# A change to a kernel

A Trainium2 kernel in Tile. Each change is traced through the code before it is run; then its result is given, and at the end why.

## The kernel

This version passes the check below. Parts that the changes do not touch are left out, as marked.

~~~python
import math
from contextlib import ExitStack
import numpy as np
import concourse.bass as bass
import concourse.tile as tile
from concourse import mybir
from concourse.masks import make_identity
F32 = mybir.dt.float32
I32 = mybir.dt.int32
U32 = mybir.dt.uint32
AF = mybir.ActivationFunctionType
ALU = mybir.AluOpType
AX = mybir.AxisListType
PSUM = bass.MemoryType.PSUM
DRAM = bass.MemoryType.DRAM
B = 16
S = 112
D = 256
T = B * S
SK = 375
CK = 125
NCH = SK // CK
G4 = 4
NG = B // G4
GC = G4 * S
NEG = -1.0e30
ALL_OFFSETS = list(range(41)) + [128, 96, 384]
OFFS = list(range(40, -1, -1)) + [96]
OFF_ROWS = [ALL_OFFSETS.index(o) for o in OFFS]
NOFF = len(OFFS)
PAD = 96
SKW = 152
class Kern:
    def __init__(self, ctx, tc, ins):
        self.tc, self.nc, self.ins = tc, tc.nc, ins
        nc = self.nc
        self.const = ctx.enter_context(tc.tile_pool(name="const", bufs=1))
        self.ps_pool = ctx.enter_context(tc.tile_pool(name="ps", bufs=8, space=PSUM))
        self.w_pool = ctx.enter_context(tc.tile_pool(name="w", bufs=6))
        self.bc_pool = ctx.enter_context(tc.tile_pool(name="bc", bufs=4))
        self.res_pool = ctx.enter_context(tc.tile_pool(name="res", bufs=1))
        self.dram = ctx.enter_context(tc.tile_pool(name="dram", bufs=1, space=DRAM))
# ... lines 43 to 56 left out
    def bank(self, name):
        return self.ps_pool.tile([128, 512], F32, tag="bank", name=name)
    def weight(self, name, k, n, src=None):
        t = self.w_pool.tile([128, 2048], F32, tag="w", name=f"w_{name}")
        v = t[:, : k * n].rearrange("p (k n) -> p k n", k=k)
        self.nc.sync.dma_start(out=v, in_=self.ins[name] if src is None else src)
        return v
    def brow(self, name, n=D):
        t = self.bc_pool.tile([128, 512], F32, tag="bc", name=f"bc_{name}")
# ... lines 66 to 70 left out
    def col(self, name):
        a, n = COL_AT[name]
        return self.cols_sb[:, a : a + n]
    def shp(self, name):
        a, n = SHAPE_AT[name]
        return self.shape_sb[:, a : a + n]
    def ev(self, out, in_):
        self.n_ev += 1
        if self.n_ev % 2:
            self.nc.vector.tensor_copy(out, in_)
        else:
            self.nc.scalar.copy(out, in_)
    def ev_affine(self, out, in_, scale, bias):
        self.n_ev += 1
        if self.n_ev % 2:
            self.nc.vector.tensor_scalar(out, in_, scale, bias, ALU.mult, ALU.add)
        else:
            self.nc.scalar.activation(out, in_, AF.Identity, bias=bias, scale=scale)
    def transpose(self, out, in_):
        k = in_.shape[0]
        self.nc.tensor.transpose(out, in_, self.ident[:k, :k])
    def mm(self, out, pairs):
        n = len(pairs)
        for i, (l, r) in enumerate(pairs):
            self.nc.tensor.matmul(out, lhsT=l, rhs=r, start=i == 0, stop=i == n - 1)
    def rstd(self, wk, var, eps, name):
        p, n = var.shape
# ... lines 98 to 102 left out
    def stats(self, wk, srcs, name):
        n, p = len(srcs), srcs[0].shape[0]
        st = wk.tile([128, 8, 6], F32, tag="bn_st", bufs=3, name=f"st_{name}")
        mv = wk.tile([128, 8, 2], F32, tag="bn_mv", bufs=3, name=f"mv_{name}")
        for i, s in enumerate(srcs):
            self.nc.vector.bn_stats(st[:p, i, :], s)
            self.nc.vector.bn_aggr(mv[:p, i, :], st[:p, i, :])
        return mv[:p, :n, :]
    def layer_norm(self, wk, src, name, xT=None, nat=None, g=None, b=None, store=None, bufs=2):
        for q in range(NG):
            self.ln_group(
                wk, src, q, name, None if xT is None else xT[:, :, q * GC : (q + 1) * GC],
                None if nat is None else nat[:, q * G4 : (q + 1) * G4, :], g, b, store, bufs,
            )
    def ln_group(self, wk, src, q, name, xT=None, nat=None, g=None, b=None, store=None, bufs=2):
        nc = self.nc
        bs = range(q * G4, (q + 1) * G4)
        mv = self.stats(wk, [src[:, i, :] for i in bs], f"{name}{q}")
        rs = self.rstd(wk, mv[:, :, 1], 1e-5, f"{name}{q}")
        xn = nat
        if nat is None:
            xn = wk.tile([S, G4, D], F32, tag="ln_xn", bufs=bufs, name=f"xn_{name}{q}")
        for j, i in enumerate(bs):
            nc.vector.tensor_scalar(xn[:, j, :], src[:, i, :], mv[:, j, 0:1], rs[:, j : j + 1], ALU.subtract, ALU.mult)
        if store is not None:
            store(q, xn)
        if xT is None:
            return
        for kk in range(2):
            ps = self.bank(f"lnT_{name}{q}{kk}")
            for j in range(G4):
                self.transpose(ps[:, j * S : (j + 1) * S], xn[:, j, kk * 128 : (kk + 1) * 128])
            if g is None:
                self.ev(xT[:, kk, :], ps[:, :GC])
            else:
# ... lines 138 to 149 stand in the diff
    shape[axis] = n
# ... lines 151 to 262 stand in the diff
    sq = wk.tile([128, 16, 64], F32, tag="l2_sq", bufs=1, name=f"sq_{name}")
    for n in range(2):
        nc.scalar.activation(sq[:p, n * 8 : n * 8 + 8, :], banks[n][:p, :].rearrange("p (h d) -> p h d", h=8), AF.Square)
    ss = wk.tile([128, 16], F32, tag="l2_ss", bufs=3, name=f"ss_{name}")
    nc.vector.tensor_reduce(ss[:p], sq[:p], AX.X, ALU.add)
    nm = wk.tile([128, 16], F32, tag="l2_nm", bufs=3, name=f"nm_{name}")
    nc.gpsimd.tensor_tensor(nm[:p], ss[:p], K.phalf[:p], ALU.pow)
    nc.vector.tensor_scalar(nm[:p], nm[:p], 1e-12, None, ALU.max)
    nc.vector.reciprocal(nm[:p], nm[:p])
    for n in range(2):
        nc.vector.tensor_tensor(
            out[:, n * 8 : n * 8 + 8, :],
            banks[n][:p, :].rearrange("p (h d) -> p h d", h=8),
            bcast(nm[:p, n * 8 : n * 8 + 8], 2, 64),
            ALU.mult,
        )
def l0_xattn(K):
    nc, tc = K.nc, K.tc
    wq, wkk, wv = (K.weight(f"L0x_{n}", 2, 1024) for n in ("wq", "wk", "wv"))
    wo = K.weight("L0x_wo", 8, D)
    w1 = K.weight("L0x_w1", 2, 1024)
    w2 = K.weight("L0x_w2", 8, D)
    g1, b1, g2, b2 = (K.col(f"L0x_{n}") for n in ("ln1_g", "ln1_b", "ln2_g", "ln2_b"))
    bo_bc, bm_bc = K.brow("L0x_bo"), K.brow("L0x_b2")
    with tc.tile_pool(name="l0x", bufs=1) as w_all:
        Q = w_all.tile([S, B, D], F32, name="Q")
        x1 = w_all.tile([S, B, D], F32, name="x1")
        with tc.tile_pool(name="l0x_a", bufs=2) as wk:
            qnT = wk.tile([128, 2, T], F32, bufs=1, name="qnT")
# ... lines 292 to 294 left out
            K.layer_norm(wk, K.x, "l0xa", nat=Q)
            K.layer_norm(wk, Q, "l0xb", xT=qnT, g=g1, b=b1)
            for b in range(B):
                nc.gpsimd.tensor_tensor(x1[:, b, :], Q[:, b, :], bo_bc[:S, :], ALU.add)
            for b in range(B):
                cx = wk.tile([CK, NCH, D], F32, tag="cx", bufs=3, name=f"cx{b}")
                nc.sync.dma_start(out=cx, in_=K.ins["ctx"][b].rearrange("(c p) d -> p c d", p=CK))
                mv = K.stats(wk, [cx[:, c, :] for c in range(NCH)], f"cx{b}")
                rs = K.rstd(wk, mv[:, :, 1], 1e-5, f"cx{b}")
                for c in range(NCH):
                    nc.vector.tensor_scalar(cx[:, c, :], cx[:, c, :], mv[:, c, 0:1], rs[:, c : c + 1], ALU.subtract, ALU.mult)
# ... lines 306 to 311 left out
                kn, vn = [], []
# ... lines 313 to 319 left out
                    v = wk.tile([CK, 1024], F32, tag="vn", bufs=4, name=f"vn{b}{c}")
# ... lines 321 to 341 left out
                qT = wk.tile([128, 8, S], F32, tag="qT", name=f"qT{b}")
                oT = wk.tile([128, 8, S], F32, tag="oT", name=f"oT{b}")
# ... lines 344 to 356 left out
        with tc.tile_pool(name="l0x_m", bufs=2) as wk:
# ... lines 358 to 372 left out
def top2(K, wk, vals, name):
# ... lines 374 to 380 left out
    pr = wk.tile([S, 2], F32, tag="t2_pr", name=f"pr_{name}")
# ... lines 382 to 388 left out
def l0_ffn(K):
    nc, tc = K.nc, K.tc
    V = nc.vector
# ... lines 392 to 399 left out
    with tc.tile_pool(name="l0f", bufs=2) as wk, tc.tile_pool(name="l0f1", bufs=1) as w1:
        cst = w1.tile([128, K.ins["l0f_cols"].shape[1]], F32, name="cst")
        nc.sync.dma_start(out=cst, in_=K.ins["l0f_cols"])
        def shp(name):
            lo, n = L0F_AT[name]
            return cst[:, lo : lo + n]
# ... lines 406 to 424 left out
        for h in range(NH):
            X = wk.tile([128, M4, 32], F32, tag="X", bufs=1, name=f"X{h}")
            OH = wk.tile([64, 4, M4, 2], F32, tag="OH", bufs=1, name=f"OH{h}")
            P = wk.tile([128, M4, 2], F32, tag="P", bufs=1, name=f"P{h}")
            for g in range(2):
                q = 2 * h + g
                xT = wk.tile([128, 2, GC], F32, tag="xT", name=f"xT{q}")
# ... lines 432 to 434 left out
                for r in range(4):
                    eng = nc.sync if r % 2 else nc.scalar
# ... lines 437 to 442 left out
                idx, pr = top2(K, wk, lgs, f"u{q}")
# ... lines 444 to 496 left out
            for r in range(2):
                idx, pr = top2(K, wk, lgs[:, r, :], f"d{h}{r}")
# ... lines 499 to 540 left out
def l1_attn(K):
# ... lines 542 to 545 left out
    with tc.tile_pool(name="l1a", bufs=2) as wk, tc.tile_pool(name="l1a1", bufs=1) as w1:
# ... lines 547 to 549 left out
        xT = w1.tile([128, 2, T], F32, name="xT")
        h = w1.tile([128, B, S], F32, name="h")
        K.layer_norm(wk, K.x, "l1a", xT=xT)
        for q in range(NG):
# ... lines 554 to 564 left out
            hq = h[:, q * G4 : (q + 1) * G4, :].rearrange("p b s -> p (b s)")
            nc.vector.scalar_tensor_tensor(hq, ps[:, :GC], K.col("L1a_Bb"), s2, ALU.add, ALU.mult)
        k = 1
        while k < S:
            for q in range(NG):
                hq = h[:, q * G4 : (q + 1) * G4, :]
# ... lines 571 to 596 left out
    K.nc.sync.dma_start(out=t, in_=K.ins["ctxT"][:, :, b * SK : (b + 1) * SK])
# ... lines 598 to 600 left out
    K.nc.sync.dma_start(out=mi, in_=K.ins["mask"][b])
# ... lines 602 to 604 left out
def softmax_rows(K, wk, banks, scale, neg, name):
# ... lines 606 to 608 left out
    mx = wk.tile([S, n], F32, tag="sm_mx", bufs=3, name=f"mx_{name}")
    sm = wk.tile([S, n], F32, tag="sm_sm", bufs=3, name=f"sm_{name}")
    for i, ps in enumerate(banks):
        if neg is None:
            nc.vector.tensor_reduce(mx[:, i : i + 1], ps[:S, :SK], AX.X, ALU.max)
        else:
            nc.vector.tensor_tensor_reduce(
                out=e[:, i, :], in0=ps[:S, :SK], in1=neg, scale=1.0, scalar=-3.0e38,
                op0=ALU.add, op1=ALU.max, accum_out=mx[:, i : i + 1],
            )
    nc.vector.tensor_scalar(mx, mx, -scale, None, ALU.mult)
    for i, ps in enumerate(banks):
        src = ps[:S, :SK] if neg is None else e[:, i, :]
        nc.scalar.activation(e[:, i, :], src, AF.Exp, bias=mx[:, i : i + 1], scale=scale, accum_out=sm[:, i : i + 1])
    nc.vector.reciprocal(sm, sm)
    return e, sm
HROW = 16
def head16(ap):
    return ap.rearrange("p (h d) -> p h d", h=16)
def head_block(t, g):
    return t[:, 4 * g : 4 * g + 4, :].rearrange("p h d -> p (h d)")
def padded_tiles(K, pool, shape, name, behind=None):
    ts = [pool.tile(shape + [16, 32], F32, tag=f"{name}{i}", name=f"{name}{i}") for i in range(2)]
    for t in ts:
        K.nc.gpsimd.memset(t, 0.0)
        if behind is not None:
            at = (slice(None),) * (len(shape) + 1) + (slice(HROW, HROW + 1),)
            K.nc.gpsimd.memset(t[at], behind)
    return ts
def add_output_bias(K, wk, wo, bv, bo, name):
    bb = wk.tile([128, 2, S], F32, tag="bv_b", bufs=1, name=f"bvb_{name}")
    K.nc.vector.tensor_copy(bb, bcast(bv, 2, S))
    ps = K.bank(f"bo_{name}")
    K.mm(ps[:S, :D], [(bb[:, kk, :], wo[:, kk, :]) for kk in range(2)])
    K.nc.vector.tensor_tensor(bo[:S], bo[:S], ps[:S, :D], ALU.add)
    for b in range(B):
        K.nc.gpsimd.tensor_tensor(K.x[:, b, :], K.x[:, b, :], bo[:S], ALU.add)
def score_banks(K, qT, kT, g, name):
    banks = [K.bank(f"ha_s{name}{g}{j}") for j in range(4)]
    for j in range(4):
        at = slice(32 * j, 32 * j + 32)
        K.nc.tensor.matmul(banks[j][:S, :SK], lhsT=qT[at, g, :], rhs=kT[at, g, :], start=True, stop=True)
    return banks
def head_values(K, po, vp, eT, c, g):
    for j in range(4):
        K.nc.tensor.matmul(
# ... lines 655 to 667 stand in the diff
    on = wk.tile([S, D], F32, tag="hf_on", name=f"hon_{name}")
    nc.vector.tensor_tensor(head16(on), pv[:, :, :16], bcast(rs, 2, 16), ALU.mult)
    ps = K.bank(f"hf_t{name}")
    for kk in range(2):
        K.transpose(ps[:, kk * S : (kk + 1) * S], on[:, kk * 128 : (kk + 1) * 128])
    o2 = wk.tile([128, 2, S], F32, tag="hf_o2", name=f"ho2_{name}")
# ... lines 674 to 680 stand in the diff
    while live:
        for i in list(live):
            try:
                last[i] = next(gens[i])
            except StopIteration:
                live.remove(i)
    return last
def l1_xattn(K):
    nc, tc = K.nc, K.tc
    wq, wkk, wv = (K.weight(f"L1x_{n}", 2, D) for n in ("wq", "wk", "wv"))
    with tc.tile_pool(name="l1x", bufs=2) as wk:
        xT = wk.tile([128, 2, T], F32, bufs=1, name="xT")
        K.layer_norm(wk, K.x, "l1x", xT=xT)
        for q in range(NG):
            qT = wk.tile([128, 2, GC], F32, tag="qT", name=f"qT{q}")
            for m in range(2):
                ps = K.bank(f"l1x_q{q}{m}")
                K.mm(ps[:, :GC], [(wq[:, kk, m * 128 : (m + 1) * 128], xT[:, kk, q * GC : (q + 1) * GC]) for kk in range(2)])
                K.ev(qT[:, m, :], ps[:, :GC])
            for i in range(G4):
# ... lines 701 to 703 left out
                kT = wk.tile([128, 2, SK], F32, tag="kT", name=f"kT{b}")
                v = wk.tile([CK, NCH, D], F32, tag="v", name=f"v{b}")
                for m in range(2):
                    ps = K.bank(f"l1x_k{b}{m}")
                    K.mm(ps[:, :SK], [(wkk[:, kk, m * 128 : (m + 1) * 128], cT[:, kk, :]) for kk in range(2)])
                    K.ev(kT[:, m, :], ps[:, :SK])
                for c in range(NCH):
                    ps = K.bank(f"l1x_v{b}{c}")
                    K.mm(ps[:CK, :D], [(cT[:, kk, c * CK : (c + 1) * CK], wv[:, kk, :]) for kk in range(2)])
                    K.ev(v[:, c, :], ps[:CK, :D])
                ps = K.bank(f"l1x_s{b}")
                K.mm(ps[:S, :SK], [(qT[:, kk, i * S : (i + 1) * S], kT[:, kk, :]) for kk in range(2)])
# ... lines 716 to 720 left out
                K.ev(eT, ps[:CK, : NCH * S].rearrange("p (c s) -> p c s", c=NCH))
# ... lines 722 to 724 left out
class Sorted:
    def __init__(self, K, pool, E, name):
        self.K, self.E, self.name = K, E, name
        self.NT = (2 * T + E * 127) // 128
        self.xd = K.dram.tile([T, D], F32, name=f"{name}_xd")
        self.ys = K.dram.tile([self.NT * 128, D], F32, name=f"{name}_ys")
        self.shapes = pool.tile([128, K.ins["sort_cols"].shape[1]], F32, name=f"{name}_shapes")
        K.nc.sync.dma_start(out=self.shapes, in_=K.ins["sort_cols"])
    def shp(self, name):
        a, n = SORT_AT[name]
        return self.shapes[:, a : a + n]
    def store_rows(self, q, xn):
        self.K.nc.sync.dma_start(out=self.xd[q * GC : (q + 1) * GC, :].rearrange("(b s) d -> s b d", b=G4), in_=xn)
    def place(self, pool, tmp, i8, pr):
        K, E, NT, nm = self.K, self.E, self.NT, self.name
        V = K.nc.vector
        self.pr = pr
# ... lines 742 to 762 left out
        st = tmp.tile([128, E, 14], F32, name=f"{nm}_st")
# ... lines 764 to 775 left out
        V.tensor_tensor(te, bcast(en, 1, NT), bcast(self.shp("tiles")[:, :NT], 2, E), ALU.is_le)
# ... lines 777 to 797 left out
        V.tensor_tensor(ot, bcast(sm[:, 1, :], 2, NT), bcast(self.shp("tiles")[:S, :NT], 1, 2 * B), ALU.is_equal)
        V.tensor_tensor(ot, ot, bcast(self.shp("token")[:S, :], 2, NT), ALU.mult)
        op = tmp.tile([S, 2 * B, 128], F32, name=f"{nm}_op")
        V.tensor_tensor(op, bcast(sm[:, 3, :], 2, 128), bcast(self.shp("rows")[:S, :], 1, 2 * B), ALU.is_equal)
        ps = K.bank(f"{nm}_list")
# ... lines 803 to 811 left out
        K, nm = self.K, self.name
# ... lines 813 to 816 left out
        ps = K.bank(f"{nm}_xT{t}")
        for kk in range(2):
            K.transpose(ps[:, kk * 128 : (kk + 1) * 128], xr[:, kk * 128 : (kk + 1) * 128])
        xT = wk.tile([128, 2, 128], F32, tag="so_xT", bufs=3, name=f"{nm}_xT{t}")
        K.ev(xT.rearrange("p k s -> p (k s)"), ps[:, :256])
        return xT
    def store(self, wk, t, ps, bias=None):
# ... lines 824 to 828 left out
        self.K.nc.sync.dma_start(out=self.ys[t * 128 : (t + 1) * 128, :], in_=y)
    def add(self, wk):
        K = self.K
# ... lines 832 to 860 left out
def l1_ffn(K):
    nc, tc = K.nc, K.tc
    wg = K.weight("L1f_wg", 2, 17)
    with tc.tile_pool(name="l1f", bufs=2) as wk, tc.tile_pool(name="l1f1", bufs=1) as w1:
        so = Sorted(K, w1, 16, "l1f")
        xT = w1.tile([128, 2, T], F32, name="xT")
        K.layer_norm(wk, K.x, "l1f", xT=xT, store=so.store_rows)
        ps = K.bank("l1f_lg")
# ... lines 869 to 872 left out
        mx = w1.tile([S, B], F32, name="mx")
# ... lines 874 to 882 left out
        i8, pr = top2_weights(K, w1, gt, True, "l1f")
# ... lines 884 to 914 left out
def l2_attn(K):
# ... lines 916 to 919 left out
    with tc.tile_pool(name="l2a", bufs=2) as wk, tc.tile_pool(name="l2a1", bufs=1) as w1:
# ... lines 921 to 924 left out
        for i in range(2):
            lefts.append(w1.tile([64, GC], F32, tag=f"left{i}", name=f"left{i}"))
            nc.gpsimd.memset(lefts[i], 0.0)
            nc.gpsimd.memset(lefts[i][:8, :], 1.0)
            rights.append(w1.tile([64, G4, 8, S], F32, tag=f"right{i}", name=f"right{i}"))
# ... lines 930 to 932 left out
            frs.append(w1.tile([S, 8, 64], F32, tag=f"fr{i}", name=f"fr{i}"))
# ... lines 934 to 936 left out
        xT = w1.tile([128, 2, T], F32, name="xT")
        K.layer_norm(wk, K.x, "l2a", nat=nat, xT=xT)
        def scores(q):
# ... lines 940 to 952 left out
            mx = wk.tile([8, G4], F32, tag="mx", name=f"mx{q}")
# ... lines 954 to 961 left out
        def attend(b):
# ... lines 963 to 968 left out
            po = K.bank(f"l2a_o{b}")
# ... lines 970 to 977 left out
            oT = wk.tile([128, 4, S], F32, tag="oT", name=f"oT{b}")
# ... lines 979 to 986 left out
            on = wk.tile([S, D], F32, tag="on", name=f"on{b}")
# ... lines 988 to 1006 left out
        ahead = None
# ... lines 1008 to 1020 left out
def l2_xattn(K):
# ... lines 1022 to 1024 left out
    wo = K.weight("L2x_wo", 2, D)
    with tc.tile_pool(name="l2x", bufs=2) as wk, tc.tile_pool(name="l2x1", bufs=1) as w1:
        vps = padded_tiles(K, w1, [CK, NCH], "vp", behind=1.0)
        kps = padded_tiles(K, w1, [CK, NCH], "kp")
        qps = padded_tiles(K, w1, [S], "qp")
        xT = w1.tile([128, 2, T], F32, name="xT")
        K.layer_norm(wk, K.x, "l2x", xT=xT, bufs=1)
        add_output_bias(K, wk, wo, K.col("L2x_vb"), K.brow("L2x_bo"), "l2x")
        for kk in range(2):
# ... lines 1034 to 1036 left out
        def project(b):
            cT = load_context(K, wk, b)
            kv = wk.tile([CK, NCH, 2, D], F32, tag="kv", name=f"kv{b}")
            kp, vp, qp = kps[b % 2], vps[b % 2], qps[b % 2]
            for c in range(NCH):
                ps = K.bank(f"l2x_kv{b}{c}")
                K.mm(ps[:CK, :], [(cT[:, kk, c * CK : (c + 1) * CK], wkv[:, kk, :]) for kk in range(2)])
                nc.vector.tensor_tensor(kv[:, c].rearrange("p f d -> p (f d)"), ps[:CK, :], bkv[:CK], ALU.add)
            yield
            ps = K.bank(f"l2x_q{b}")
            K.mm(ps[:S, :D], [(xT[:, kk, b * S : (b + 1) * S], wq[:, kk, :]) for kk in range(2)])
            qn = wk.tile([S, D], F32, tag="qn", name=f"qn{b}")
            nc.vector.tensor_tensor(qn, ps[:S, :D], bq[:S], ALU.add)
            mq = K.stats(wk, [qn], f"l2x_q{b}")
            rq = K.rstd(wk, mq[:, :, 1], 1e-6, f"l2x_q{b}")
            mv = K.stats(wk, [kv[:, c, f, :] for c in range(NCH) for f in range(2)], f"l2x_kv{b}")
            rs = K.rstd(wk, mv[:, :, 1], 1e-6, f"l2x_kv{b}")
            nc.vector.tensor_scalar(qp[:, :, :16], head16(qn), mq[:, 0, 0:1], rq[:, 0:1], ALU.subtract, ALU.mult)
            for c in range(NCH):
                for f, (t, eng) in enumerate(((kp, nc.vector), (vp, nc.gpsimd))):
                    i = 2 * c + f
                    eng.tensor_scalar(t[:, c, :, :16], head16(kv[:, c, f, :]), mv[:, i, 0:1], rs[:, i : i + 1], ALU.subtract, ALU.mult)
            yield
            ps = K.bank(f"l2x_qT{b}")
            qT = wk.tile([128, 4, S], F32, tag="qT", name=f"qT{b}")
            for g in range(4):
                K.transpose(ps[:, g * S : (g + 1) * S], head_block(qp, g))
            for g in range(4):
                nc.scalar.activation(qT[:, g, :], ps[:, g * S : (g + 1) * S], AF.Identity, bias=qb[:, g : g + 1], scale=qs[:, g : g + 1])
            kT = wk.tile([128, 4, SK], F32, tag="kT", name=f"kT{b}")
            for g in range(4):
                ps = K.bank(f"l2x_kT{b}{g}")
                for c in range(NCH):
                    K.transpose(ps[:, c * CK : (c + 1) * CK], head_block(kp[:, c], g))
                nc.scalar.activation(kT[:, g, :], ps[:, :SK], AF.Identity, bias=kb[:, g : g + 1], scale=ks[:, g : g + 1])
                if g % 2:
                    yield
            yield qT, kT, vp, load_mask(K, wk, b)
# ... lines 1075 to 1080 left out
                mx = wk.tile([S, 2, 4], F32, tag="mx", bufs=3, name=f"mx{b}{g}")
# ... lines 1082 to 1111 left out
def l2_ffn(K):
    nc, tc = K.nc, K.tc
    wr = K.weight("L2f_wr", 2, 8)
    with tc.tile_pool(name="l2f", bufs=2) as wk, tc.tile_pool(name="l2f1", bufs=1) as w1:
# ... lines 1116 to 1119 left out
        with tc.tile_pool(name="l2f_r", bufs=1) as wr1:
            xT = wr1.tile([128, 2, T], F32, name="xT")
# ... lines 1122 to 1128 left out
            i8, pr = top2_weights(K, w1, lgs, False, "l2f")
# ... lines 1130 to 1158 left out
def l3_generate(K, pool, wg):
    nc = K.nc
    K.l3w, K.l3b = {}, {}
# ... lines 1162 to 1169 left out
        K.l3w[n] = pool.tile([128, k, m], F32, tag=f"l3w_{n}", name=f"l3w_{n}")
    K.l3b["col"] = pool.tile([128, 12], F32, tag="l3b_col", name="l3b_col")
    for n in ("ca", "cp", "cm"):
        K.l3b[n] = pool.tile([128, D], F32, tag=f"l3b_{n}", name=f"l3b_{n}")
    cc = K.col("L3a_bcol").rearrange("p (f n) -> p f n", f=4)
    tmp = wg.tile([128, 12], F32, tag="tmpc", name="l3tmpc")
    for lo, hi, n in ((0, 4, "ca"), (4, 12, "cf")):
        combine(K.l3b["col"][:, lo:hi], [cc[:, i, lo:hi] for i in range(4)], K.col(f"L3a_{n}_Wl_b"), tmp[:, lo:hi])
    for n in ("ca", "cp", "cm"):
        yield
        st = wg.tile([128, 4, 512], F32, tag="st", name=f"str_{n}")
# ... lines 1181 to 1184 left out
    for n, k, m in L3A_W:
        flat = K.l3w[n].rearrange("p k n -> p (k n)")
        for lo in range(0, k * m, 512):
            yield
            st = wg.tile([128, 4, 512], F32, tag="st", name=f"st_{n}{lo}")
# ... lines 1190 to 1192 left out
def l3_attn(K):
    nc, tc = K.nc, K.tc
    ws, bias = K.l3w, K.l3b
    with tc.tile_pool(name="l3a", bufs=2) as wk, tc.tile_pool(name="l3a1", bufs=1) as w1:
# ... lines 1197 to 1200 left out
        vps = [w1.tile([S, 16, 32], F32, tag=f"vp{i}", name=f"vp{i}") for i in range(2)]
# ... lines 1202 to 1208 left out
            nc.vector.tensor_scalar(qb[:, p, :], bias["col"][:, 0:2], par[:, p : p + 1], None, ALU.mult)
        hT, qz, kT = {}, {}, {}
        def project(q):
            at = slice(q * G4, (q + 1) * G4)
            K.ln_group(wk, K.x, q, "l3aa", nat=hs[:, at, :])
            yield
            hT[q] = wk.tile([128, 2, GC], F32, tag="hT", name=f"hT{q}")
            K.ln_group(wk, hs, q, "l3ab", xT=hT[q], g=K.col("L3a_ln1_g"), b=K.col("L3a_ln1_b"))
            for b in range(q * G4, (q + 1) * G4):
                nc.gpsimd.tensor_tensor(hs[:, b, :], hs[:, b, :], bias["cp"][:S], ALU.add)
            yield
            qz[q] = wk.tile([128, 2, 2, GC], F32, tag="qz", name=f"qz{q}")
            kT[q] = wk.tile([128, 2, GC], F32, tag="kT", name=f"kT{q}")
            for m in range(4):
                ps = K.bank(f"l3a_qk{q}{m}")
                K.mm(ps[:, :GC], [(ws["ca"][:, kk, m * 128 : (m + 1) * 128], hT[q][:, kk, :]) for kk in range(2)])
                if m < 2:
                    nc.vector.tensor_scalar(qz[q][:, 0, m, :], ps[:, :GC], par[:, 0:1], qb[:, 0, m : m + 1], ALU.mult, ALU.add)
                    nc.scalar.activation(qz[q][:, 1, m, :], ps[:, :GC], AF.Identity, bias=qb[:, 1, m : m + 1], scale=par[:, 1:2])
                else:
                    nc.scalar.activation(kT[q][:, m - 2, :], ps[:, :GC], AF.Identity, bias=bias["col"][:, m : m + 1])
                yield
        es, pos = {}, {}
        def weights(b, hf):
# ... lines 1233 to 1243 left out
            for u, ps in enumerate(banks):
                pv = ps[:S, :GC].rearrange("p (h s) -> p h s", h=4)
                nc.vector.copy_predicated(pv, bcast(tri, 1, 4), low.rearrange("p (h s) -> p h s", h=4))
                mx = wk.tile([S, 2, 4], F32, tag="mx", bufs=4, name=f"mx{b}{hf}{u}")
# ... lines 1248 to 1253 left out
        def values(b, hf):
            q, i = divmod(b, G4)
            vp = vps[b % 2]
# ... lines 1257 to 1295 left out
        for k, (b, hf) in enumerate(units):
# ... lines 1297 to 1311 left out
def l3_xattn(K):
    nc, tc = K.nc, K.tc
    wq, wkk, wv = (K.weight(f"L3x_{n}", 2, m) for n, m in (("wq", 512), ("wk", 512), ("wv", D)))
    wo = K.weight("L3x_wo", 2, D)
    bq, bk = K.col("L3x_bq"), K.col("L3x_bk")
    with tc.tile_pool(name="l3x", bufs=2) as wk, tc.tile_pool(name="l3x1", bufs=1) as w1:
        vps = padded_tiles(K, w1, [CK, NCH], "vp", behind=1.0)
        shifts = padded_tiles(K, w1, [S], "shift")
        xT = w1.tile([128, 2, T], F32, name="xT")
# ... lines 1321 to 1323 left out
        def first(b):
            q, i = divmod(b, G4)
            if i == 0:
                qTs[q] = wk.tile([128, 4, GC], F32, tag="qT", name=f"qT{q}")
# ... lines 1328 to 1331 left out
            qT = qTs[q][:, :, i * S : (i + 1) * S]
            cT = load_context(K, wk, b)
            kT = wk.tile([128, 4, SK], F32, tag="kT", name=f"kT{b}")
            vp = vps[b % 2]
# ... lines 1336 to 1341 left out
            mx = wk.tile([S, 16], F32, tag="mx", name=f"mx{b}")
# ... lines 1343 to 1358 left out
        def second(b, q2, kT, vp):
            po = K.bank(f"l3x_o{b}")
# ... lines 1361 to 1388 left out
def l3_ffn(K):
    nc, tc = K.nc, K.tc
    with tc.tile_pool(name="l3f_w", bufs=2) as wt:
        ones = wt.tile([128, 128], F32, name="ones")
        nc.vector.memset(ones, 1.0)
        def ternary(name, k, n):
# ... lines 1395 to 1397 left out
            nc.vector.tensor_reduce(sm[:, 0:16], wf.rearrange("p (a c) -> p a c", a=16), AX.X, ALU.add, apply_absolute_value=True)
            nc.vector.tensor_reduce(sm[:, 16:17], sm[:, 0:16], AX.X, ALU.add)
# ... lines 1400 to 1404 left out
            lo = wt.tile([128, 2048], F32, tag="lo", name=f"lo_{name}")
            nc.vector.tensor_scalar(lo, wf, sm[:, 19:20], None, ALU.is_lt)
            nc.vector.scalar_tensor_tensor(wf, wf, sm[:, 18:19], lo, ALU.is_gt, ALU.subtract)
# ... lines 1408 to 1410 left out
    with tc.tile_pool(name="l3f", bufs=2) as wk, tc.tile_pool(name="l3f1", bufs=1) as w1:
        xT = w1.tile([128, 2, T], F32, name="xT")
        K.layer_norm(wk, K.x, "l3f", xT=xT)
        lw, lb = K.col("L3f_ln_w"), K.col("L3f_ln_b")
        for q in range(NG):
            hn = wk.tile([S, G4, 1024], F32, tag="hn", name=f"hn{q}")
            for i in range(G4):
                b = q * G4 + i
                st = wk.tile([S, 2, 6], F32, tag="st", name=f"st{b}")
                mv = wk.tile([S, 2], F32, tag="mv", name=f"mv{b}")
                for n in range(2):
# ... lines 1422 to 1424 left out
                    nc.vector.bn_stats(st[:, n, :], hn[:, i, n * 512 : (n + 1) * 512])
                nc.vector.bn_aggr(mv, st)
                rs = K.rstd(wk, mv[:, 1:2], 1e-5, f"l3f{b}")
                nc.vector.tensor_scalar(hn[:, i, :], hn[:, i, :], mv[:, 0:1], rs, ALU.subtract, ALU.mult)
# ... lines 1429 to 1434 left out
            for i in range(G4):
                ps = K.bank(f"l3f_o{q}{i}")
                K.mm(ps[:S, :D], [(hT[:, m, i * S : (i + 1) * S], wpj[:, m, :]) for m in range(8)])
                K.add_to_x(q * G4 + i, ps[:S, :D])
PHASES = [l0_attn, l0_xattn, l0_ffn, l1_attn, l1_xattn, l1_ffn, l2_attn, l2_xattn, l2_ffn, l3_attn, l3_xattn, l3_ffn]
ROWS = []
COL_AT = {}
SHAPE_AT = {}
SORT_AT = {}
L0F_AT = {}
def lay_w(w):
    w = np.asarray(w)
    o, i = w.shape
# ... lines 1448 to 1458 stand in the diff
    p[:, :16] = w.reshape(16, 16, -1)
    return lay_w(p.reshape(512, -1))
def lay_heads_col(v, behind=0.0):
    p = np.zeros((16, 32), np.float32)
    p[:, :16] = np.asarray(v).reshape(16, 16)
    p[:, HROW] = behind
    return lay_col(p.reshape(-1))
def layout(x):
    f = np.float32
    a = {}
    ROWS.clear()
    COL_AT.clear()
# ... lines 1471 to 1473 left out
    rows, cols, shapes, sorts, l0f = [], [], [], [], []
    def row(name, v):
        ROWS.append(name)
        rows.append(np.asarray(v).reshape(1, D))
    def col(name, v):
        COL_AT[name] = (sum(c.shape[1] for c in cols), v.shape[1])
        cols.append(v)
    def shape(name, v, at=SHAPE_AT, to=shapes):
        full = np.zeros((128, v.shape[1]), f)
        full[: v.shape[0]] = v
        at[name] = (sum(c.shape[1] for c in to), v.shape[1])
        to.append(full)
    def sort(name, v):
        shape(name, v, SORT_AT, sorts)
    a["x"] = np.asarray(x["x"])
# ... lines 1489 to 1499 stand in the diff
        a[f"L0x_{n}"] = lay_w(np.asarray(x[f"L0_xattn_{n}"]).T)
    for n in ("wo", "w2"):
        a[f"L0x_{n}"] = lay_w(np.asarray(x[f"L0_xattn_{n}"]).T)
    for n in ("ln1_g", "ln1_b", "ln2_g", "ln2_b", "b1"):
        col(f"L0x_{n}", lay_col(x[f"L0_xattn_{n}"]))
    row("L0x_bo", x["L0_xattn_bo"])
    row("L0x_b2", x["L0_xattn_b2"])
    p = "L0_ffn_"
    a["L0f_wup"] = lay_w(x[p + "W_up"])
    w = np.tile(np.asarray(x[p + "W_down"]).reshape(64, 64, 64).transpose(1, 2, 0), (2, 1, 1))
    for i in range(2):
        a[f"L0f_wdown{i}"] = np.ascontiguousarray(w[:, i * 32 : (i + 1) * 32, :])
    for n in "AB":
        t = [np.asarray(x[p + f"{n}_{d}"]).reshape(64, 2048) for d in ("up", "down")]
        a[f"L0f_tab{n}"] = np.ascontiguousarray(np.concatenate(t))[:, None]
    col("L0f_sup", np.tile(np.asarray(x[p + "scale_up"])[None], (128, 1)))
    col("L0f_sdown", np.tile(np.asarray(x[p + "scale_down"])[None], (128, 1)))
    n_, p_ = np.arange(112)[:, None], np.arange(128)[None]
    for name, v in (
        ("ones", np.ones((128, 128), f)),
        ("expert", np.arange(128)[:, None] % 64),
        ("perm4", n_ == np.arange(112)[None] % 28 * 4 + np.arange(112)[None] // 28),
        ("mod4", n_ % 4 == p_ // 32),
        ("fourth", n_ // 4 == np.arange(28)[None]),
        ("bup", np.tile(np.asarray(x[p + "bias_up"]).reshape(64, 64), (2, 1))),
        ("bdown", np.tile(np.asarray(x[p + "bias_down"]).reshape(32, 32), (4, 1))),
    ):
        shape(name, v.astype(f), L0F_AT, l0f)
    p = "L1_attn_"
    a["L1a_s1"], a["L1a_s2"], a["L1a_b"] = lay_w(x[p + "s_w1"]), lay_w(x[p + "s_w2"]), lay_w(x[p + "B_w"])
    a["L1a_c"], a["L1a_d"], a["L1a_g"] = lay_w(x[p + "C_w"]), lay_w(x[p + "D_w"]), lay_w(x[p + "g_w"])
    A = np.asarray(x[p + "A"])
    a["L1a_A"] = np.ascontiguousarray(np.stack([A, A.T], 1))
    for n, m in (("sb1", "s_b1"), ("sb2", "s_b2"), ("Bb", "B_b")):
        col(f"L1a_{n}", lay_col(x[p + m]))
    for n, m in (("Cb", "C_b"), ("Db", "D_b"), ("gb", "g_b")):
        row(f"L1a_{n}", x[p + m])
    a["ctxT"] = np.ascontiguousarray(np.asarray(x["ctx_1024"]).reshape(B * SK, 2, 128).transpose(2, 1, 0))
    a["mask"] = np.asarray(x["mask_BxSxS2_ik0"])
    for n in "qkv":
        a[f"L1x_w{n}"] = lay_w(x[f"L1_xattn_W{n}"])
    p = "L1_ffn_"
    a["L1f_wg"] = lay_w(np.concatenate([np.asarray(x[p + "Wg"]), np.asarray(x[p + "Wsg"])]))
    a["L1f_sgate"], a["L1f_sup"], a["L1f_sdown"] = (lay_w(x[p + n]) for n in ("Ws_gate", "Ws_up", "Ws_down"))
    a["L1f_e"] = np.stack([
        np.concatenate([lay_w(x[p + "We_gate"][e]), lay_w(x[p + "We_up"][e]), lay_w(x[p + "We_down"][e]).reshape(128, 2, 128)], 1)
        for e in range(16)
    ])
    shape("iota16", np.tile(np.arange(16, dtype=f)[None], (128, 1)))
    p = "L2_attn_"
    a["L2a_wlr"] = lay_w(np.concatenate([np.asarray(x[p + "Wl"]), np.asarray(x[p + "Wr"])]))
# ... lines 1551 to 1579 left out
    sort("rows", np.tile(np.arange(128, dtype=f)[None], (128, 1)))
    sort("tiles", np.tile(np.arange(44, dtype=f)[None], (128, 1)))
# ... lines 1582 to 1588 left out
    bias = {n: [np.asarray(v) for v in (x[p + n + "_sub_b"][0], x[p + n + "_sub_b"][1], x[p + n + "_W_b"], x[p + n + "_B_b"])] for n in ("ca", "cp", "cf", "cm")}
# ... lines 1590 to 1616 left out
def program(tc, ins, out, phases):
    with ExitStack() as ctx:
        K = Kern(ctx, tc, ins)
# ... lines 1620 to 1622 left out
        for phase in phases:
            if phase in (l2_ffn, l3_attn) and not hasattr(K, "l3pool"):
# ... lines 1625 to 1627 left out
                if phase is l3_attn:
                    with tc.tile_pool(name="l3g", bufs=2) as wg:
# ... lines 1630 to 1635 left out
def kernel(**inputs):
# ... lines 1637 to 1639 left out
    arrays, ins = {}, {}
    for name, v in layout(inputs).items():
        arrays[f"in_{name}"] = v
        ins[name] = nc.dram_tensor(f"in_{name}", v.shape, mybir.dt.from_np(v.dtype), kind="ExternalInput").ap()
# ... lines 1644 to 1647 left out
~~~

## The check

Each version is built for the chip and then run in the instruction-level simulator with its race detector on. The run must end, and the outputs must be finite and agree with the reference within bounds. A version can fail by a data race, a semaphore race, a deadlock, NaN or inf, wrong values, a read of memory that it has not written, or a refusal by the build. The simulator fills memory that was never written with NaN and refuses most reads of bytes that still belong to an earlier tile. Tile gives a tile its slot at its first write; tiles of one tag take their slots in the order in which the code first writes them, while other ready work may be reordered; a deadlock over slots is found when the kernel is built.

## Change 1, to the kernel above

~~~diff
--- before.py
+++ after.py
@@ -138,12 +138,6 @@
                 self.ev_affine(xT[:, kk, :], ps[:, :GC], g[:, kk : kk + 1], b[:, kk : kk + 1])
     def add_to_x(self, b, ps):
         self.nc.vector.tensor_tensor(self.x[:, b, :], self.x[:, b, :], ps, ALU.add)
-    def heads_out(self, wk, po, w, name):
-        oT = wk.tile([128, GC], F32, tag="ho_oT", bufs=2, name=f"hoT_{name}")
-        self.ev(oT, po[:, :GC])
-        pj = self.bank(f"ho_{name}")
-        self.mm(pj[:S, :D], [(oT[:, hq * S : (hq + 1) * S], w[:, hq, :]) for hq in range(4)])
-        return pj[:S, :D]
 def bcast(ap, axis, n):
     a = ap.unsqueeze(axis)
     shape = list(a.shape)
@@ -151,112 +145,130 @@
     return a.to_broadcast(shape)
 def l0_attn(K):
     nc, tc = K.nc, K.tc
+    V = nc.vector
     wqkv = [K.weight(f"L0a_qkv{kk}", 1, 768) for kk in range(2)]
-    wout = K.weight("L0a_out", 4, D)
-    skew = K.dram.tile([2, 64, S * (SKW + 1)], F32, name="skew")
+    wout = K.weight("L0a_out", 2, D)
+    NB = (NOFF + 7) // 8
+    slots = [K.dram.tile([16, S * (SKW + 1)], F32, name=f"skew{i}") for i in range(4)]
     with tc.tile_pool(name="l0a", bufs=2) as wk, tc.tile_pool(name="l0a1", bufs=1) as w1:
-        zero = w1.tile([128, 1071], F32, name="zero")
-        nc.vector.memset(zero, 0.0)
-        nc.scalar.dma_start(
-            out=skew.rearrange("s n e -> (s n) e").rearrange("p (r e) -> p r e", r=16),
-            in_=bcast(zero, 1, 16),
-        )
+        zero = w1.tile([112, 2448], F32, name="zero")
+        V.memset(zero, 0.0)
+        for slot in slots:
+            nc.scalar.dma_start(out=slot.rearrange("n (r e) -> (n r) e", r=7), in_=zero)
         ew = w1.tile([128, NOFF], F32, name="ew")
-        nc.vector.tensor_scalar(ew, K.col("L0a_embed"), 1.0, 0.25, ALU.add, ALU.mult)
-        R = w1.tile([128, 2, NOFF, 32], F32, name="R")
-        head = K.shp("head16x2").rearrange("p (f h) -> p f h", f=2)
+        V.tensor_scalar(ew, K.col("L0a_embed"), 1.0, 0.25, ALU.add, ALU.mult)
+        R = w1.tile([128, 2, NOFF // 2, 2, 32], F32, name="R")
+        head = K.shp("head16x4").rearrange("p (f x h) -> p f x h", f=2, x=2)
         for hf in range(2):
-            nc.vector.tensor_tensor(R[:, hf], bcast(ew, 2, 32), bcast(head[:, hf, :], 1, NOFF), ALU.mult)
+            for x in range(2):
+                e = ew.rearrange("p (a x) -> p a x", x=2)[:, :, x]
+                V.tensor_tensor(R[:, hf, :, x, :], bcast(e, 2, 32), bcast(head[:, hf, x, :], 1, NOFF // 2), ALU.mult)
         bias = w1.tile([S, 16, NOFF], F32, name="bias")
         nc.sync.dma_start(out=bias, in_=K.ins["L0a_pos"].to_broadcast([S, 16, NOFF]))
-        nc.vector.tensor_tensor(bias, bias, bcast(K.shp("band")[:S, :], 1, 16), ALU.add)
-        gain = w1.tile([S, 16], F32, name="gain")
-        nc.sync.dma_start(out=gain, in_=K.ins["L0a_gain"].to_broadcast([S, 16]))
-        xT = w1.tile([128, 2, T], F32, name="xT")
-        K.layer_norm(wk, K.x, "l0a", xT=xT)
-        for q in range(NG):
-            qT = wk.tile([128, 2, GC], F32, tag="qT", name=f"qT{q}")
-            kp = wk.tile([128, 2, G4, PAD + S], F32, tag="kp", name=f"kp{q}")
-            vn = wk.tile([S, G4, 16, 32], F32, tag="vn", bufs=1, name=f"vn{q}")
-            nc.gpsimd.memset(kp[:, :, :, :PAD], 0.0)
-            nc.gpsimd.memset(vn[:, :, :, 16:], 0.0)
+        V.tensor_tensor(bias, bias, bcast(K.shp("band")[:S, :], 1, 16), ALU.add)
+        for kk in range(2):
+            V.tensor_scalar(wout[:, kk, :], wout[:, kk, :], K.col("L0a_gain")[:, kk : kk + 1], None, ALU.mult)
+        vps = padded_tiles(K, w1, [S], "vp", behind=1.0)
+        prs = [w1.tile([128, 2, G4, S], F32, tag=f"pr{i}", name=f"pr{i}") for i in range(4)]
+        for t in prs:
+            nc.gpsimd.memset(t, 0.0)
+        xT, qT, kT, sT = {}, {}, {}, {}
+        def project(q):
+            xT[q] = wk.tile([128, 2, GC], F32, tag="xT", name=f"xT{q}")
+            K.ln_group(wk, K.x, q, "l0a", xT=xT[q])
+            yield
+            qT[q] = wk.tile([128, 2, G4, S], F32, tag="qT", name=f"qT{q}")
+            kT[q] = wk.tile([128, 2, G4, S], F32, tag="kT", name=f"kT{q}")
             for m in range(4):
                 ps = K.bank(f"l0a_qk{q}{m}")
-                K.mm(ps[:, :GC], [(wqkv[kk][:, 0, m * 128 : (m + 1) * 128], xT[:, kk, q * GC : (q + 1) * GC]) for kk in range(2)])
-                if m < 2:
-                    K.ev(qT[:, m, :], ps[:, :GC])
-                else:
-                    K.ev(kp[:, m - 2, :, PAD:], ps[:, :GC].rearrange("p (b s) -> p b s", b=G4))
-            for i in range(G4):
-                c = (q * G4 + i) * S
-                ps = K.bank(f"l0a_v{q}{i}")
-                K.mm(ps[:S, :D], [(xT[:, kk, c : c + S], wqkv[kk][:, 0, 512:768]) for kk in range(2)])
-                K.ev(vn[:, i, :, :16], ps[:S, :D].rearrange("p (h d) -> p h d", h=16))
-            sT = wk.tile([128, 11, GC], F32, tag="sT", bufs=1, name=f"sT{q}")
-            for c in range(11):
-                npq = min(4, NOFF - 4 * c)
-                ps = K.bank(f"l0a_s{q}{c}")
-                prs = []
-                for hf in range(2):
-                    for pi in range(npq):
-                        p = 4 * c + pi
-                        off = OFFS[p]
-                        pr = wk.tile([128, G4, S], F32, tag="pr", bufs=6, name=f"pr{q}_{p}_{hf}")
-                        eng = nc.gpsimd if (2 * p + hf) % 3 == 2 else nc.vector
-                        eng.tensor_tensor(pr, qT[:, hf, :].rearrange("p (b s) -> p b s", b=G4), kp[:, hf, :, PAD - off : PAD - off + S], ALU.mult)
-                        nc.tensor.matmul(
-                            ps[32 * pi : 32 * pi + 32, :GC],
-                            lhsT=R[:, hf, p, :],
-                            rhs=pr.rearrange("p b s -> p (b s)"),
-                            start=hf == 0,
-                            stop=hf == 1,
-                        )
-                K.ev(sT[: 32 * npq, c, :], ps[: 32 * npq, :GC])
-            sc = wk.tile([S, G4, 16, NOFF], F32, tag="sc", bufs=1, name=f"sc{q}")
-            for i in range(G4):
-                for c4 in range(0, 11, 4):
-                    ps = K.bank(f"l0a_st{q}{i}{c4}")
-                    for c in range(c4, min(c4 + 4, 11)):
-                        npq = min(4, NOFF - 4 * c)
-                        K.transpose(ps[:S, (c - c4) * 128 : (c - c4) * 128 + 32 * npq], sT[: 32 * npq, c, i * S : (i + 1) * S])
-                    lo, hi = 4 * c4, min(4 * c4 + 16, NOFF)
-                    nc.vector.tensor_tensor(
-                        sc[:, i, :, lo:hi],
-                        ps[:S, : 32 * (hi - lo)].rearrange("p (o h) -> p h o", h=32)[:, :16, :],
-                        bias[:, :, lo:hi],
-                        ALU.add,
+                K.mm(ps[:, :GC], [(wqkv[kk][:, 0, m * 128 : (m + 1) * 128], xT[q][:, kk, :]) for kk in range(2)])
+                nc.scalar.copy((qT if m < 2 else kT)[q][:, m % 2].rearrange("p b s -> p (b s)"), ps[:, :GC])
+                yield
+        def products(q, c):
+            if c == 0:
+                sT[q] = wk.tile([128, NB, GC], F32, tag="sT", name=f"sT{q}")
+            n = min(8, NOFF - 8 * c)
+            ps = K.bank(f"l0a_s{q}{c}")
+            for p in range(8 * c, 8 * c + n):
+                off, pi = OFFS[p], (p - 8 * c) // 2
+                V.tensor_tensor(prs[p % 4][:, :, :, off:], qT[q][:, :, :, off:], kT[q][:, :, :, : S - off], ALU.mult)
+                if p % 2 == 0:
+                    continue
+                for k in range(4):
+                    x, hf = divmod(k, 2)
+                    nc.tensor.matmul(
+                        ps[32 * pi : 32 * pi + 32, :GC], lhsT=R[:, hf, p // 2, x, :],
+                        rhs=prs[(p - 1 + x) % 4][:, hf].rearrange("p b s -> p (b s)"), start=k == 0, stop=k == 3,
                     )
-            sv = sc.rearrange("p b h o -> p (b h) o")
-            mx = wk.tile([S, G4 * 16], F32, tag="mx", name=f"mx{q}")
-            nc.vector.tensor_reduce(mx, sv, AX.X, ALU.max)
-            nc.vector.tensor_tensor(sv, sv, bcast(mx, 2, NOFF), ALU.subtract)
-            nc.scalar.activation(sv, sv, AF.Exp)
-            rg = wk.tile([S, G4, 16], F32, tag="rg", name=f"rg{q}")
-            rgf = rg.rearrange("p b h -> p (b h)")
-            nc.vector.tensor_reduce(rgf, sv, AX.X, ALU.add)
-            nc.vector.reciprocal(rgf, rgf)
-            nc.vector.tensor_tensor(rg, rg, bcast(gain, 1, G4), ALU.mult)
-            nc.vector.tensor_tensor(sv, sv, bcast(rgf, 2, NOFF), ALU.mult)
-            slot = skew[q % 2]
+            nc.scalar.copy(sT[q][: 16 * n, c, :], ps[: 16 * n, :GC])
+        def finish(b):
+            q, i = divmod(b, G4)
+            sc = wk.tile([S, 16, NOFF], F32, tag="sc", name=f"sc{b}")
+            st = []
+            for c4 in range(0, NB, 4):
+                ps = K.bank(f"l0a_st{b}{c4}")
+                for c in range(c4, min(c4 + 4, NB)):
+                    n = 16 * min(8, NOFF - 8 * c)
+                    K.transpose(ps[:S, (c - c4) * 128 : (c - c4) * 128 + n], sT[q][:n, c, i * S : (i + 1) * S])
+                st.append(ps)
+            yield
+            for c4, ps in zip(range(0, NB, 4), st):
+                lo, hi = 8 * c4, min(8 * c4 + 32, NOFF)
+                V.tensor_tensor(sc[:, :, lo:hi], ps[:S, : 16 * (hi - lo)].rearrange("p (o h) -> p h o", h=16), bias[:, :, lo:hi], ALU.add)
+            mx = wk.tile([S, 16], F32, tag="mx", name=f"mx{b}")
+            V.tensor_reduce(mx, sc, AX.X, ALU.max)
+            V.tensor_tensor(sc, sc, bcast(mx, 2, NOFF), ALU.subtract)
+            nc.scalar.activation(sc, sc, AF.Exp)
+            slot = slots[b % 4]
             diag = slot.rearrange("n (t c) -> t n c", c=SKW + 1)
             with nc.allow_non_contiguous_dma(reason="one offset apart from the band"):
-                nc.sync.dma_start(out=diag[:, :, 0:41], in_=sv[:, :, 0:41])
-                nc.sync.dma_start(out=diag[PAD - 1 : S - 1, :, SKW - 55 : SKW - 54], in_=sv[PAD:S, :, 41:42])
+                nc.sync.dma_start(out=diag[:, :, 0:41], in_=sc[:, :, 0:41])
+                nc.sync.dma_start(out=diag[PAD - 1 : S - 1, :, SKW - 55 : SKW - 54], in_=sc[PAD:S, :, 41:42])
             rows = slot[:, : S * SKW].rearrange("n (t c) -> t n c", c=SKW)
-            for i in range(G4):
-                b = q * G4 + i
-                po = K.bank(f"l0a_o{b}")
-                for hq in range(4):
-                    a = wk.tile([S, 4, S], F32, tag="a", bufs=3, name=f"a{b}_{hq}")
-                    nc.sync.dma_start(out=a, in_=rows[:, i * 16 + hq * 4 : i * 16 + hq * 4 + 4, 40:])
-                    ps = K.bank(f"l0a_t{b}{hq}")
-                    for h in range(4):
-                        K.transpose(ps[:S, h * S : (h + 1) * S], a[:, h, :])
-                    aT = wk.tile([S, 4, S], F32, tag="aT", name=f"aT{b}_{hq}")
-                    K.ev(aT, ps[:S, :GC].rearrange("p (h s) -> p h s", h=4))
-                    for h in range(4):
-                        K.mm(po[32 * h : 32 * h + 32, hq * S : (hq + 1) * S], [(vn[:, i, hq * 4 + h, :], aT[:, h, :])])
-                K.add_to_x(b, K.heads_out(wk, po, wout, f"l0a{b}"))
+            a = wk.tile([S, 16, S], F32, tag="a", name=f"a{b}")
+            for g in range(0, 16, 8):
+                nc.sync.dma_start(out=a[:, g : g + 8], in_=rows[:, g : g + 8, 40:])
+            vp = vps[b % 2]
+            ps = K.bank(f"l0a_v{b}")
+            K.mm(ps[:S, :D], [(xT[q][:, kk, i * S : (i + 1) * S], wqkv[kk][:, 0, 512:768]) for kk in range(2)])
+            nc.scalar.copy(vp[:, :, :16], head16(ps[:S, :D]))
+            yield
+            po = K.bank(f"l0a_o{b}")
+            for g in range(4):
+                ps = K.bank(f"l0a_t{b}{g}")
+                for h in range(4):
+                    K.transpose(ps[:S, h * S : (h + 1) * S], a[:, 4 * g + h, :])
+                aT = wk.tile([S, 4, S], F32, tag="aT", name=f"aT{b}_{g}")
+                nc.scalar.copy(aT.rearrange("p h s -> p (h s)"), ps[:S, :GC])
+                for j in range(4):
+                    K.mm(po[32 * j : 32 * j + 32, g * S : (g + 1) * S], [(vp[:, 4 * g + j, :], aT[:, j, :])])
+            yield from heads_steps(K, wk, po, wout, K.x[:, b, :], f"l0a{b}")
+        zip_steps(project(0))
+        blocks = [(q, c) for q in range(NG) for c in range(NB)]
+        todo, pending, k = [], [], 0
+        ahead = iter(())
+        while k < len(blocks) or todo or pending:
+            third = pending.pop(0)[0] if pending and pending[0][1] + (2 if k < len(blocks) else 1) <= k else None
+            first = finish(todo.pop(0)) if todo else None
+            for g in (third, first):
+                if g is not None:
+                    next(g)
+            if k < len(blocks):
+                q, c = blocks[k]
+                if c == 0:
+                    ahead = project(q + 1) if q + 1 < NG else iter(())
+                products(q, c)
+                next(ahead, None)
+                if c == NB - 1:
+                    todo += range(q * G4, (q + 1) * G4)
+            if third is not None:
+                next(third)
+            if first is not None:
+                next(first)
+                pending.append((first, k))
+            if third is not None:
+                zip_steps(third)
+            k += 1
 def l2_normalise(K, wk, banks, out, name):
     nc = K.nc
     p = out.shape[0]
@@ -655,13 +667,14 @@
             po[32 * j : 32 * j + 32, g * S : (g + 1) * S], lhsT=vp[:, c, 4 * g + j, :], rhs=eT[:, j, :],
             start=c == 0 and g == 0, stop=c == NCH - 1 and g == 3,
         )
-def heads_finish(K, wk, po, wo, into, name):
+def heads_steps(K, wk, po, wo, into, name):
     nc = K.nc
     oT = wk.tile([128, 4, S], F32, tag="hf_oT", name=f"hoT_{name}")
     nc.scalar.copy(oT.rearrange("p g s -> p (g s)"), po[:, :GC])
     ps = K.bank(f"hf_n{name}")
     for g in range(4):
         K.transpose(ps[:S, g * 128 : (g + 1) * 128], oT[:, g, :])
+    yield
     pv = ps[:S, :].rearrange("p (h d) -> p h d", h=16)
     rs = wk.tile([S, 16], F32, tag="hf_rs", name=f"hrs_{name}")
     nc.vector.reciprocal(rs, pv[:, :, HROW])
@@ -674,7 +687,11 @@
     nc.scalar.copy(o2.rearrange("p k s -> p (k s)"), ps[:, : 2 * S])
     ps = K.bank(f"hf_w{name}")
     K.mm(ps[:S, :D], [(o2[:, kk, :], wo[:, kk, :]) for kk in range(2)])
+    yield
     nc.vector.tensor_tensor(into, into, ps[:S, :D], ALU.add)
+def heads_finish(K, wk, po, wo, into, name):
+    for _ in heads_steps(K, wk, po, wo, into, name):
+        pass
 def zip_steps(*gens):
     last = [None] * len(gens)
     live = list(range(len(gens)))
@@ -1448,11 +1465,6 @@
     return np.ascontiguousarray(w.T.reshape(i // 128, 128, o).transpose(1, 0, 2))
 def lay_col(v):
     return np.asarray(v).reshape(-1, 128).T
-def lay_heads_out(w):
-    w = np.asarray(w)
-    p = np.zeros((4, 4, 32, w.shape[1]), w.dtype)
-    p[:, :, :16] = w.reshape(4, 4, 16, -1)
-    return np.ascontiguousarray(p.reshape(4, 128, -1).transpose(1, 0, 2))
 def lay_heads_in(w):
     w = np.asarray(w)
     p = np.zeros((16, 32, w.shape[1]), w.dtype)
@@ -1489,11 +1501,12 @@
     w = lay_w(np.asarray(x["L0_attn_w_qkv"]).T)
     for kk in range(2):
         a[f"L0a_qkv{kk}"] = np.ascontiguousarray(w[:, kk : kk + 1, :])
-    a["L0a_out"] = lay_heads_out(x["L0_attn_w_out"])
+    a["L0a_out"] = lay_w(np.asarray(x["L0_attn_w_out"]).T)
     a["L0a_pos"] = np.ascontiguousarray(np.asarray(x["L0_attn_pos_bias"])[OFF_ROWS].T)[None]
-    a["L0a_gain"] = np.asarray(x["L0_attn_if_gain"])[None]
+    col("L0a_gain", lay_col(np.repeat(np.asarray(x["L0_attn_if_gain"]), 16)))
     col("L0a_embed", np.tile(np.asarray(x["L0_attn_scale_embed"])[OFF_ROWS].T, (8, 1)))
-    shape("head16x2", (np.arange(128)[:, None] // 16 + 8 * (np.arange(64) // 32)[None] == (np.arange(64) % 32)[None]).astype(f))
+    c = np.arange(128)[None]
+    shape("head16x4", (np.arange(128)[:, None] // 16 + 8 * (c // 64) + 16 * (c // 32 % 2) == c % 32).astype(f))
     shape("band", np.where(np.arange(S)[:, None] >= np.array(OFFS)[None], 0.0, NEG).astype(f))
     a["ctx"] = np.asarray(x["ctx_1024"])
     for n in ("wq", "wk", "wv", "w1"):
~~~

### Trace

1. The diff, hunk by hunk.
   - Hunk at 138: `heads_out` is removed with its tag `ho_oT` and its bank.
   - `l0_attn`, setup: `wout` becomes a 2×256 weight. Four DRAM slots [16, 17136] replace `skew`. `zero` is [112, 2448], `R` is [128,2,21,2,32], and `vps` (2) and `prs` (4) are new tiles in `w1`.
   - `l0_attn`, work: generators `project` and `finish` and the function `products` use pool `wk` (bufs=2), tags `xT`, `qT`, `kT`, `sT`, `sc`, `mx`, `a`, `aT`, and PSUM tag `bank` (8). A driver loop interleaves them.
   - `heads_finish` becomes the generator `heads_steps` with two yields, plus a draining wrapper.
   - Layout: `lay_heads_out` is removed, `L0a_out` is now `lay_w`, `L0a_gain` is a column, and `head16x4` replaces `head16x2`.

2. DRAM slots. 112·153 = 17136, and 17136/7 = 2448. `"n (r e) -> (n r) e", r=7` gives 16·7 = 112 rows of 2448, matching `zero`, so every byte is written before a read. `diag` element (t, j) sits at 153t + j = 152t + (t + j), and reads start at column 40, so key s = t + j − 40 = t − off. For off 96: (t−1)·153 + 97 = 152t + (t − 56), and 40 + t − 96 = t − 56. Both agree. The four slots have no `tag`, only distinct names. Whether an untagged tile takes its tag from `name` is not shown in the printed lines, so nothing rests on it.

3. Stale parts of `prs`. The product writes `[:, :, :, off:]` only. Does the part below `off` harm? For q=0, p=41 (off 96) uses `prs[1]`, where [3:96] still holds p=37. For q=1, p=0 (off 40) uses `prs[0]`, where [:40] holds p=40. All of it is finite, since `nc.gpsimd.memset(t, 0.0)` covered the tile. The score rows with s < off get `band` = −1e30, and exp gives 0. Closed by `V.tensor_tensor(sc[:, :, lo:hi], ..., bias[:, :, lo:hi], ALU.add)`.

4. `products` pairing. p=0,1 use `prs[0]`, `prs[1]`. At p=1 the four matmuls take x=0,0,1,1 with `prs[(p - 1 + x) % 4]` = 0,0,1,1, start at k=0 and stop at k=3. At p=41: `prs[0]`, `prs[1]`, c=5, n=2, pi=0, and the copy takes 32 rows. `head16x4` puts head h of x at row 16x+h, so block row = 16·offset + h, as the transposed view `"p (o h) -> p h o", h=16` expects. Groups at different pi lie in different 32-partition quadrants, which the Trainium skill's PSUM page states are independent for `first_mm`. The values hold.

5. Normalisation and output. `behind=1.0` puts 1 in column 16 of every head of `vps`, so po row 16 of each 32-block is the sum of exps, and `heads_steps` divides by it. Gain multiplies `wout` rows: `np.repeat(gain, 16)` through `lay_col` gives feature kk·128 + p, the same order as `lay_w`. GpSimd touches only SBUF here, and PSUM is read by VectorE and ScalarE. Nothing illegal appears.

6. PSUM bank count, in code order within one iteration. `third` step 3 holds `hf_n` (1), `first` step 1 holds two `st` banks (3), `products` adds one and copies it out, and `project` adds at most the two lnT banks in turn. `third` step 4 adds `hf_t` and `hf_w`. The live count stays under 8. Does any bank's last read depend on a later slot of another tag? That requires the `wk` tags.

7. `wk` tags with short lives. `a`: written in step 2 at iteration k, read in step 3 at k+2 before `first` writes the next `a`, so two are live. `vps[b % 2]`: same spacing. `qT`, `kT`: `qT[2]` is first written at k=7, and `qT[0]` is last read by `products(0, 5)` at k=5. `sT`: `sT[2]` is first written at k=12, while `sT[0]` is last read in step 1 of `finish(3)` at k=9. All fit two slots.

8. Tag `xT`, bufs=2 from `tc.tile_pool(name="l0a", bufs=2)`. Writers: `xT[q] = wk.tile([128, 2, GC], F32, tag="xT", ...)` filled by `ln_group`. Readers: the qk matmuls of `project(q)` and, in step 2 of `finish(b)`, `K.mm(ps[:S, :D], [(xT[q][:, kk, i * S : (i + 1) * S], ...)])`. By hand:
   - Before the loop: `project(0)` writes `xT[0]` (slot 0).
   - k=0: q=0, c=0, `ahead = project(1)`, and `next(ahead)` writes `xT[1]` (slot 1).
   - k=1 to 4: the qk matmuls of `project(1)`. k=5: c = NB−1 = 5, `todo` becomes [0,1,2,3].
   - k=6: `first = finish(0)` does step 1. q=1, c=0: `ahead = project(2)`, `products(1, 0)`, then `next(ahead)` writes `xT[2]`. Only after that does `next(first)` run step 2 of `finish(0)`, which reads `xT[0]`.
   - k=7, 8, 9: step 2 of `finish(1)`, `finish(2)`, `finish(3)`, each reading `xT[0]`.
   So `xT[2]` is first written while `xT[0]` has four reads still to come in code order and `xT[1]` has its own: three live tiles for two slots.

9. Can the scheduler get round it by moving the four v matmuls ahead of the evacuation into `xT[2]`? They need `xT[0]`, `wqkv` and a bank. Bank order in code:
   - k=6: s(1,0), lnT for q=2 (two banks), v(0).
   - k=7: st(1) two banks, s(1,1), then qk(2, m=0) from `next(ahead)`, then v(1) from `next(first)`.
   v(0) can go, since it precedes qk(2,0). v(1) comes after it in tag `bank`, and tiles of one tag get their first writes in code order. The first write of qk(2,0) is the matmul with `rhs` `xT[q][:, kk, :]`, q=2, so it needs `xT[2]` filled. The evacuation `self.ev(xT[:, kk, :], ps[:, :GC])` needs a slot of tag `xT`. Slot 0 frees after v(3), and slot 1 holds `xT[1]`, read by v(4) to v(7) from k=12 on. Both lie behind qk(2,0).

10. The cycle: qk(2,0) waits for `xT[2]`; `xT[2]` waits for release of `xT[0]`; that release waits for v(1), v(2), v(3); v(1) waits for its bank's turn behind qk(2,0). Do free banks help? No: the wait is for order within the tag, not for a free bank. Other ready work (st transposes, products) does not release `xT[0]`. The cycle does not depend on timing, so it is on every schedule.

11. Weighing. Slot layout, stale products, pairing, normalisation and the bank count all held in steps 2 to 6. The certain fault is the third live `xT` in a two-slot tag, with the bank order closing the loop, first met at k=6 and 7 with q=2. A deadlock over slots is found when the kernel is built. Forecast: the build stops on a deadlock before any value is computed.

Verdict before the run: it deadlocks (chance of passing: 5 in 100).

### Result

The version deadlocked.

~~~text
DeadlockException: Deadlock detected!
Tile w_L0x_wo_2326 (needed by I-2327, InstDMACopy from kernel.py::62) is waiting for a slot of tag 'w' of pool 'w' (bufs=6); all of that tag's slots are held by w_L0a_out_94, w_L0a_qkv0_90, w_L0a_qkv1_92, w_L0x_wk_2322, w_L0x_wq_2320, w_L0x_wv_2324.
Tile bc_L2a_gamma_14793 (needed by I-14794, InstDMACopy from kernel.py::67) is waiting for a slot of tag 'bc' of pool 'bc' (bufs=4); all of that tag's slots are held by bc_L0x_b2_2334, bc_L0x_bo_2332, bc_L1a_Cb_11360, bc_L1a_gb_11364.
Tile xT2_413 (needed by I-444, InstTensorCopy from kernel.py::82) is waiting for a slot of tag 'xT' of pool 'l0a' (bufs=2); all of that tag's slots are held by xT0_138, xT1_215.
If the tiles on a line above must be live at the same time, raise bufs= for their tag or give some of them another tag.
  line 1658, in kernel: with tile.TileContext(nc) as tc:
~~~

## Trying a fix

Step 8 of the trace found this fault: the message's `xT2_413`, waiting with `bufs=2` while `xT0_138` and `xT1_215` hold tag `xT`, is its third live tile. The `w` and `bc` lines wait for later phases' tiles. A third slot keeps the interleaving, where delaying `project` would not.

~~~diff
--- before.py
+++ after.py
@@ -175,5 +175,5 @@
         xT, qT, kT, sT = {}, {}, {}, {}
         def project(q):
-            xT[q] = wk.tile([128, 2, GC], F32, tag="xT", name=f"xT{q}")
+            xT[q] = wk.tile([128, 2, GC], F32, tag="xT", bufs=3, name=f"xT{q}")
             K.ln_group(wk, K.x, q, "l0a", xT=xT[q])
             yield
~~~

With three slots `xT[2]` fills at k=6 beside `xT[0]` and `xT[1]`. `xT[3]` comes at k=12, after `finish(3)` read `xT[0]` at k=9, so three suffice. The slot costs 3584 bytes per partition; the printed tiles then total roughly 201000 of about 212992 usable, with the left-out constants still to add. That space, and values or races never yet run behind the deadlock, are the remaining risks. Chance of passing: 84 in 100.

The patched version passed the check.

The run confirms the third slot for `xT` and that the other tags fit; the patched version was not run on a chip. The patch cures the fault and gives up 3584 bytes per partition, no overlap. The forecast's "the printed tiles then total roughly 201000" is off: that sum also counts 16384 bytes for `K.x`, whose tile is made in left-out lines. Its sentence on the `w` and `bc` lines is also loose: there tiles of later phases, `w_L0x_wo_2326` and `bc_L2a_gamma_14793`, are the ones that wait, and three of the six `w` slots are held by weights of `l0_attn` itself.

## Why change 1 failed

A new tile of a tag takes its slot at its first write, and with all slots held that write waits for the last use of an older tile. Tiles of one tag are first written in code order, so a read that would free the slot cannot run early if its own bank stands behind the blocked work. Both rules come from how Tile gives out slots. Before the change one `xT` of width T was filled before the loop.

On a chip. The build stops while the instructions are being ordered, so no program exists and nothing reaches a chip.

The trace in hindsight. The forecast of a deadlock was right, and by the reported cause. Steps 8 and 9 decided it, and they hold; the list of step 9 for k=6 leaves out the two `st` banks of `finish(0)`, which come before s(1,0) and do not touch the cycle. The count of step 6 leaves out the v bank of step 2 of `finish` and the `po` and `l0a_t` banks of its step 3; they are copied out within their own steps, and the bound of 8 still holds.

The message settles the holders of the tag. It does not name the bank link of step 10, which rests on the code and Tile's order. The patched version, with only `bufs=3` changed, settles that the `skew0` to `skew3` tiles left open in step 2, the stale `prs` parts of step 3 and the two-slot tags of step 7 do not fail the check. No second fault showed.

To carry over. When a loop is turned into interleaved generators, list for each tag the first write of the newest tile and the last read of the oldest in the new code order. If more tiles are live than `bufs`, check whether the outstanding reads can run early or stand behind the blocked tile in another tag such as the PSUM banks.
